# A change to a kernel

A Trainium2 kernel in raw Bass for eight cores. Each change is traced through the code before it is run; then its result is given, and at the end why.

## The inputs

From the reference program:

~~~python
kernel_name = 'mk_lm_tower_d1_tok_ids512_r4_b547d7'
~~~

The reference program's inputs, by name, type and shape, before any split over the cores:

~~~text
x: int32 [32, 512]
L0_tok_emb_weight: float32 [125, 128]
L0_tok_conv_weight: float32 [128, 1, 2]
L0_attn_attention_weights: float32 [128, 128]
L0_ffn_Ins_tk: float32 [1, 16, 128]
L0_ffn_gate_w: float32 [128, 8]
L0_ffn_expert_w: float32 [8, 128, 128]
L0_ffn_expert_b: float32 [8, 128]
L0_ffn_gamma_w: float32 [8, 128]
L0_ffn_beta_w: float32 [8, 128, 128]
L0_ffn_rmod_w: float32 [128, 8]
~~~

## The kernel

This version passes the check below. Parts that the changes do not touch are left out, as marked.

~~~python
import concourse.bass as bass
from concourse import mybir
from contextlib import ExitStack
def tower_kernel(
    nc: bass.Bass,
    tokens: bass.AP,
    emb_weight: bass.AP,
    conv_weight: bass.AP,
    attn_weight: bass.AP,
    instructions: bass.AP,
    gate_weight: bass.AP,
    expert_weight: bass.AP,
# ... lines 13 to 17 left out
):
# ... lines 19 to 23 left out
    AX = mybir.AxisListType
    B, S = tokens.shape
    V, D = emb_weight.shape
    E = gate_weight.shape[1]
    NI = instructions.shape[1]
    P = 128
    J = S // P
    HE = E // 2
    EPS = 1e-5
    QMAX = 127.0
    ROUND = 12582912.0
    COARSE = 16.0
# ... lines 36 to 45 left out
    with ctx:
        def sb(name, shape, dt):
            return ctx.enter_context(nc.sbuf_tensor(name, shape, dt))
        def sem(name):
# ... lines 50 to 56 stand in the diff
        taps_lo = sb("taps_lo", [P, 2], fp16)
        table_hi = sb("table_hi", [P, 2, D], fp16)
# ... lines 59 to 93 left out
        conv_max = sb("conv_max", [P, 1], fp32)
# ... lines 95 to 100 left out
        quant_inv = sb("quant_inv", [P, 2], fp32)
# ... lines 102 to 110 left out
        eps = sb("eps", [P, J], fp32)
# ... lines 112 to 124 left out
        u1 = sets("u1_", [P, J, D + 4], fp32)
        shift1 = sets("shift1_", [P, J], fp32)
        stats1 = sets("stats1_", [P, J, 6], fp32)
        mv1 = sets("mv1_", [P, J, 2], fp32)
        var1 = sets("var1_", [P, J], fp32)
# ... lines 130 to 160 left out
        cpack = sets("cpack", [P, J, 32], fp16)
# ... lines 162 to 170 left out
        ps_y = [bank(f"ps_y{n}") for n in range(2)]
        ps_o = [bank(f"ps_o{n}") for n in range(2)]
        ps_a = bank("ps_a")
        ps_b = bank("ps_b")
        O_STEP = 256
        ps_embed = [ps_a, ps_o[0], ps_o[1], ps_b]
        ps_tokens = [ps_y[0], ps_y[1], ps_y[0], ps_y[1]]
        ps_top = ps_s[0]
        ps_taps = ps_s[1]
        ps_ffn = [ps_b] * (B - 1) + [ps_a]
# ... lines 181 to 184 left out
        loaded = {n: sem(f"loaded_{n}") for n in ("emb", "conv", "attn", "gate", "expert", "bias", "beta", "small")}
        y_loaded = sem("y_loaded")
        out_stored = sem("out_stored")
# ... lines 188 to 193 stand in the diff
        ident16_made = sem("ident16_made")
# ... lines 195 to 200 stand in the diff
        emb_max_mm = sem("emb_max_mm")
        attn_max_found = sem("attn_max_found")
# ... lines 203 to 220 left out
        taps_split = sem("taps_split")
        taps_mm = sem("taps_mm")
        table_ready = sem("table_ready")
# ... lines 224 to 234 left out
        mv1_done = sem("mv1_done")
        var1_done = sem("var1_done")
# ... lines 237 to 292 left out
        def _(sp):
            sp.dma_start(emb[0:112, :], emb_weight[0:112, :]).then_inc(loaded["emb"], 16)
            sp.dma_start(emb[112:V, :], emb_weight[112:V, :]).then_inc(loaded["emb"], 16)
            sp.dma_start(attn_w[:, :], attn_weight).then_inc(loaded["attn"], 16)
            sp.dma_start(gate_w[:, :], gate_weight).then_inc(loaded["gate"], 16)
            sp.dma_start(ins_w[:, :], instructions[0, :, :]).then_inc(loaded["small"], 16)
            sp.dma_start(gamma_w[:, :], gamma_weight).then_inc(loaded["small"], 16)
            sp.dma_start(rmod_w[:, :], rmod_weight).then_inc(loaded["small"], 16)
            sp.dma_start(expert_b[:, :], expert_bias).then_inc(loaded["bias"], 16)
            sp.dma_start(expert_w[:, :, :], expert_weight.rearrange("e l d -> l e d")).then_inc(loaded["expert"], 16)
            sp.dma_start(beta_w[:, :, :], beta_weight.rearrange("e h d -> h e d")).then_inc(loaded["beta"], 16)
            for b in range(B - 1):
                sp.wait_ge(finished[b], J)
                sp.dma_start(out_rows[b, :, :, :], out_sb[b][:, :, :]).then_inc(out_stored, 16)
            for half in range(2):
                js = slice(half * J // 2, (half + 1) * J // 2)
                sp.wait_ge(finished[B - 1], (half + 1) * J // 2)
                sp.dma_start(out_rows[B - 1, :, js, :], out_sb[B - 1][:, js, :]).then_inc(out_stored, 16)
            sp.wait_ge(out_stored, 16 * (B + 1))
        @block.tensor
        def _(pe):
            def keep_warm(bank, count):
                for n in range(count):
                    nc.tensor.matmul(bank[:, 0:256], warm[:, 0:P], warm[:, 0:256], start=True, stop=True)
            def spread_rows(b):
# ... lines 318 to 326 stand in the diff
                nc.tensor.matmul(ps_s[0][:, 0:P], conv_max[:, :].to_broadcast([P, P]), ident[:, :],
                                 start=True, stop=True).then_inc(conv_max_mm, 1)
            def spread_emb_max():
                pe.wait_ge(emb_max_found, 1)
                nc.tensor.matmul(ps_o[1][:, 0:V], emb_max[0:V, :].to_broadcast([V, P]), ident[0:V, 0:V],
                                 start=True, stop=True).then_inc(emb_max_mm, 1)
            def spread_taps():
                pe.wait_ge(taps_split, 1)
                for part, columns in enumerate((taps_hi, taps_lo)):
                    for k in range(2):
                        at = (2 * part + k) * D
                        last = nc.tensor.matmul(ps_s[1][0:V, at:at + D], columns[:, k:k + 1].to_broadcast([P, V]),
# ... lines 339 to 345 stand in the diff
            def spread_weight_max():
                pe.wait_ge(means_out, 2)
                pe.wait_ge(weight_max_found, 2)
                for n in range(2):
                    last = nc.tensor.matmul(ps_y[0][:, n * P:(n + 1) * P],
                                            weight_max[:, n + 1:n + 2].to_broadcast([P, P]), ident[:, :],
                                            start=True, stop=True)
                last.then_inc(weight_max_mm, 1)
            def instruction_means():
# ... lines 355 to 357 left out
                pe.wait_ge(loaded["small"], 48)
                nc.tensor.matmul(ps_y[0][:, 0:P], ins_w[:, :], sixteenth[:, :], start=True, stop=True)\
                  .then_inc(means_mm, 1)
                nc.tensor.transpose(ps_y[1][:, 0:E], gamma_w[:, :], ident[0:E, 0:E]).then_inc(means_mm, 1)
            def mean_products():
                pe.wait_ge(means_out, 2)
                nc.tensor.matmul(ps_y[1][:, 0:E], ins_mean[:, :], rmod_w[:, :], start=True, stop=True)
                nc.tensor.matmul(ps_y[1][:, E:2 * E], ins_mean[:, :], gamma_t[:, :], start=True, stop=True)
                nc.tensor.matmul(ps_y[1][0:E, P:2 * P], gamma_t[:, :], ins_mean[:, :], start=True, stop=True)\
                  .then_inc(means_mm, 1)
            def centre_gate():
                pe.wait_ge(centre_made, 1)
                pe.wait_ge(gam_ready, 1)
                nc.tensor.matmul(ps_y[1][:, 0:E], centre[:, :], gate_w[:, :], start=True, stop=True)\
                  .then_inc(gate_mm, 1)
            def centre_experts(half):
# ... lines 374 to 382 left out
            def bias_products():
# ... lines 384 to 392 left out
            def spread_bias_max():
                pe.wait_ge(bias_max_found, 1)
                nc.tensor.matmul(ps_y[0][:, 0:P], bias_max[:, :].to_broadcast([P, P]), ident[:, :],
                                 start=True, stop=True).then_inc(bias_max_mm, 1)
# ... lines 397 to 450 left out
            def turn_h2(b, half):
# ... lines 452 to 459 left out
                for j in range(half * J // 2, (half + 1) * J // 2):
                    last = nc.tensor.transpose(ps_ffn[b][:, j * P:(j + 1) * P], h2[b][:, j, :], ident[:, :])
                last.then_inc(h2_mm, 1)
            def gate(b):
# ... lines 464 to 466 left out
                for j in range(J):
                    rows = slice(j * P, (j + 1) * P)
                    for n, (h, w) in enumerate(((h2T_hi, gate_hi), (h2T_hi, gate_lo), (h2T_lo, gate_hi))):
                        last = nc.tensor.matmul(ps_ffn[b][:, j * E:(j + 1) * E], h[b][:, rows], w[:, :],
                                                start=(n == 0), stop=(n == 2))
                last.then_inc(g_mm, 1)
            def turn_combine(b):
                pe.wait_ge(consts_made, 1)
                pe.wait_ge(pick_step, (b + 1) * PICK)
                nc.tensor.transpose(ps_ffn[b][:, 0:P // 2].bitcast(fp16),
                                    cpack[b][:, :, :].rearrange("p j c -> p (j c)"), ident16[:, :]).then_inc(ct_mm, 1)
            def bias_rows(b):
# ... lines 479 to 483 left out
            def experts(b, j, half):
# ... lines 485 to 489 left out
                if before is None:
                    pe.wait_ge(tanh_done, B * J)
                elif before >= 0:
# ... lines 493 to 498 left out
                for n, (h, w) in enumerate(((h2T_hi, expert_hi), (h2T_hi, expert_lo), (h2T_lo, expert_hi))):
                    last = nc.tensor.matmul(banks[half][:, :], h[b][:, rows], w[:, es, :],
# ... lines 501 to 629 stand in the diff
                act.wait_ge(tokens_made, 1)
                act.wait_ge(rows_mm, b + 1)
                nc.scalar.activation(off[b][0:V, :], ps_y[b % 2][0:V, :], ACT.Abs, bias=minus_id[0:V, 0:1])\
# ... lines 633 to 636 left out
            def attn_out():
                act.wait_ge(loaded["attn"], 16)
                act.wait_ge(attn_scaled, 1)
                nc.scalar.activation(attn_hi[:, :], attn_w[:, :], ACT.Copy, scale=inv_step[:, 0:1])\
                  .then_inc(attn_hi_done, 1)
            def means_copy():
                act.wait_ge(means_mm, 1)
                nc.scalar.activation(ins_mean[:, :], ps_y[0][:, 0:P], ACT.Copy).then_inc(means_out, 1)
                act.wait_ge(means_mm, 2)
                nc.scalar.activation(gamma_t[:, :], ps_y[1][:, 0:E], ACT.Copy).then_inc(means_out, 1)
# ... lines 647 to 664 left out
            def norm_1(b):
                act.wait_ge(shift1_done[b], 1)
                for j in range(J):
                    nc.scalar.activation(u1[b][:, j, 0:D], h1[b][:, j, :], ACT.Identity,
                                         bias=shift1[b][:, j:j + 1], scale=rstd1[b][:, j:j + 1]).then_inc(u1_done[b], 1)
            def u1_hi(b):
                act.wait_ge(t_mm, b + 1)
                nc.scalar.activation(uT_hi[b][:, :], ps_a[:, :], ACT.Copy, scale=LIFT).then_inc(uthi_done, 1)
            def p_hi(b):
                act.wait_ge(p_mm, b + 1)
                nc.scalar.activation(pT_hi[b][:, :], ps_a[:, :], ACT.Copy, scale=PROJ_SCALE).then_inc(phi_done, 1)
            def tanh(b, t):
# ... lines 677 to 682 left out
            def exp(b, pair):
# ... lines 684 to 688 left out
            def h2_hi(b):
                act.wait_ge(h2_mm, b * 2 + 2)
                nc.scalar.activation(h2T_hi[b][:, :], ps_ffn[b][:, :], ACT.Copy, scale=unscale[:, 3:4])\
                  .then_inc(h2hi_done, 1)
            def gate_exp(b):
                act.wait_ge(route, b * ROUTE + 4)
                nc.scalar.activation(expo[b][:, :, :], below[b][:, :, :], ACT.Exp).then_inc(gexp_done, 1)
            def combine_out(b):
                act.wait_ge(ct_mm, b + 1)
                nc.scalar.activation(cT[b][:, :], ps_ffn[b][:, 0:P // 2].bitcast(fp16), ACT.Copy).then_inc(ct_done, 1)
            def y_out(b, j):
# ... lines 700 to 705 left out
                for n in range(HE):
                    y = y_slot(b, j)[0][1][:, n * D:(n + 1) * D]
                    last = nc.scalar.activation(y_odd[i // 2 % 4][:, i % 2, n, :], y, ACT.Copy,
                                                scale=combine_y[b][:, j, HE + n:HE + n + 1])
                last.then_inc(y_odd_done, 1)
# ... lines 711 to 776 stand in the diff
            y_out(2, 3)
            combine_out(3)
            y_out(3, 0)
            y_out(3, 1)
            y_out(3, 2)
            y_out(3, 3)
        @block.vector
        def _(dve):
            count = [0]
            def link(ins):
                count[0] += 1
                ins.then_inc(dve_setup, 1)
                dve.wait_ge(dve_setup, count[0])
            def powers(cols):
                link(nc.vector.tensor_scalar(step_of[:, cols].bitcast(i32), step_of[:, cols].bitcast(i32),
                                             EXPONENT_BITS, None, ALU.bitwise_and))
                link(nc.vector.reciprocal(inv_step[:, cols], step_of[:, cols]))
            def measure_emb():
                dve.wait_ge(loaded["emb"], 32)
# ... lines 796 to 803 stand in the diff
                nc.vector.tensor_reduce(quant_top[:, 1:2], ps_s[0][:, 0:P], AX.X, ALU.max)
                dve.wait_ge(emb_max_mm, 1)
                link(nc.vector.tensor_reduce(quant_top[:, 0:1], ps_o[1][:, 0:V], AX.X, ALU.max))
# ... lines 807 to 815 stand in the diff
                                               ALU.subtract, ALU.subtract).then_inc(taps_split, 1)
            def quantize_emb():
                nc.vector.tensor_tensor(h_scale[:, :], quant_step[:, 0:1], quant_step[:, 1:2], ALU.mult)
                link(nc.vector.tensor_scalar(emb_q[0:V, :], emb[0:V, :], quant_inv[0:V, 0:1], ROUND,
                                             ALU.mult, ALU.add))
            def make_table():
                dve.wait_ge(taps_mm, 1)
                rows = emb_q[0:V, :].unsqueeze(1).to_broadcast([V, 2, D])
                for part, table in enumerate((table_hi, table_lo)):
                    taps = ps_s[1][0:V, 2 * part * D:2 * (part + 1) * D].rearrange("p (k d) -> p k d", k=2)
                    nc.vector.scalar_tensor_tensor(table[0:V, :, :], rows, ROUND, taps, ALU.subtract, ALU.mult)\
                      .then_inc(table_ready, 1)
            def measure_attn():
                dve.wait_ge(loaded["attn"], 16)
                nc.vector.tensor_reduce(weight_max[:, 0:1], attn_w[:, :], AX.X, ALU.max, apply_absolute_value=True)\
                  .then_inc(attn_max_found, 1)
            def measure_gate():
                dve.wait_ge(loaded["gate"], 16)
                nc.vector.tensor_reduce(weight_max[:, 1:2], gate_w[:, :], AX.X, ALU.max, apply_absolute_value=True)\
                  .then_inc(weight_max_found, 1)
            def measure_experts():
                dve.wait_ge(loaded["expert"], 16)
                nc.vector.tensor_reduce(weight_max[:, 2:3], expert_w[:, :, :], AX.XY, ALU.max,
                                        apply_absolute_value=True).then_inc(weight_max_found, 1)
# ... lines 840 to 847 left out
            def make_scales():
# ... lines 849 to 860 left out
            def split_attn():
                dve.wait_ge(attn_hi_done, 1)
                nc.vector.scalar_tensor_tensor(attn_lo[:, :], attn_w[:, :], inv_step[:, 0:1], attn_hi[:, :],
                                               ALU.mult, ALU.subtract).then_inc(attn_ready, 1)
            def split_gate():
# ... lines 866 to 870 left out
            def take_means():
# ... lines 872 to 877 left out
            def scale_gam():
                dve.wait_ge(scales_ready, 1)
                dve.wait_ge(gam_ready, 1)
                nc.vector.tensor_scalar(gam_y[:, :], gam[:, :], unscale[:, 2:3], None, ALU.mult)\
                  .then_inc(gam_y_ready, 1)
            def measure_bias():
                dve.wait_ge(bias_mm, 1)
                link(nc.vector.tensor_copy(bias_row[:, :], ps_y[0][:, 0:D]))
                nc.vector.tensor_reduce(bias_max[:, :], bias_row[:, :], AX.X, ALU.max, apply_absolute_value=True)\
                  .then_inc(bias_max_found, 1)
            def scale_bias():
# ... lines 889 to 896 left out
            def one_hot(b):
                dve.wait_ge(tokens_made, 1)
                dve.wait_ge(rows_mm, b + 1)
                nc.vector.tensor_scalar(onehot[b][0:V, 1:S + 1], ps_y[b % 2][0:V, :], vocab_id[0:V, 0:1], None,
                                        ALU.is_equal).then_inc(onehot_ready[b], 1)
            def stats_1(b):
                for j in range(J):
                    if b == 0 and j % (J // 2) == 0:
                        dve.wait_ge(h_relu, 1 + 2 * j // J)
                    elif j == 0:
                        dve.wait_ge(h_relu, 2 * b + 2)
                    last = nc.vector.bn_stats(stats1[b][:, j, :], h1[b][:, j, :])
                last.then_inc(st1_done, 1)
            def aggregate_1(b):
                dve.wait_ge(st1_done, b + 1)
                nc.vector.memset(idle[:, b:b + 1], 0.0)
# ... lines 913 to 918 stand in the diff
                                               ALU.mult, ALU.mult).then_inc(shift1_done[b], 1)
            def norm_1_on_vector(b):
                dve.wait_ge(rstd1_done, b + 1)
                for j in range(J):
                    nc.vector.tensor_scalar(u1[b][:, j, 0:D], h1[b][:, j, :], mv1[b][:, j, 0:1], rstd1[b][:, j:j + 1],
                                            ALU.subtract, ALU.mult).then_inc(u1_done[b], 1)
            def u1_lo(b):
                dve.wait_ge(uthi_done, b + 1)
                nc.vector.scalar_tensor_tensor(uT_lo[b][:, :], ps_a[:, :], LIFT, uT_hi[b][:, :],
                                               ALU.mult, ALU.subtract).then_inc(utlo_done, 1)
            def p_lo(b):
                dve.wait_ge(phi_done, b + 1)
                nc.vector.scalar_tensor_tensor(pT_lo[b][:, :], ps_a[:, :], PROJ_SCALE, pT_hi[b][:, :],
                                               ALU.mult, ALU.subtract).then_inc(plo_done, 1)
            def invert_sums(b, half):
                dve.wait_ge(o_mm, b * J + half * 2 + 2)
                nc.vector.reciprocal(inv_z[b][:, half, :], ps_o[half][:, D::O_STEP]).then_inc(invz_done, 1)
            def residual(b, half):
                dve.wait_ge(invz_done, b * 2 + half + 1)
                for n in range(2):
                    last = nc.vector.scalar_tensor_tensor(
# ... lines 940 to 942 left out
            def stats_2(b):
                dve.wait_ge(h2_done, b * 2 + 2)
                for j in range(J):
                    last = nc.vector.bn_stats(stats2[b][:, j, :], h2[b][:, j, :])
                last.then_inc(st2_done, 1)
            def aggregate_2(b):
                dve.wait_ge(st2_done, b + 1)
                nc.vector.memset(idle[:, B + b:B + b + 1], 0.0)
                for j in range(J):
                    last = nc.vector.bn_aggr(mv2[b][:, j, :], stats2[b][:, j, :])
                last.then_inc(mv2_done, 1)
            def h2_lo(b):
                dve.wait_ge(h2hi_done, b + 1)
                nc.vector.scalar_tensor_tensor(h2T_lo[b][:, :], ps_ffn[b][:, :], unscale[:, 3:4], h2T_hi[b][:, :],
                                               ALU.mult, ALU.subtract).then_inc(h2lo_done, 1)
            def routing(b, n):
# ... lines 959 to 964 left out
                if n == 1:
                    dve.wait_ge(g_mm, b + 1)
                    dve.wait_ge(gate_scaled, b + 1)
                    ins = nc.vector.tensor_tensor(routed("gated", b),
                                                  ps_ffn[b][:, 0:J * E].rearrange("p (j e) -> p j e", j=J),
                                                  over(gate_scale[b][:, :]), ALU.mult)
                elif n == 2:
                    ins = nc.vector.tensor_tensor(routed("logits", b), routed("gated", b), every_tile(router_gamma[:, :]),
# ... lines 973 to 975 left out
                elif n == 4:
                    ins = nc.vector.tensor_tensor(below[b][:, :, :], routed("logits", b), over(top1[b][:, :]),
# ... lines 978 to 997 left out
                elif n == 12:
                    ins = nc.vector.tensor_tensor(routed("rank2", b), routed("tied2", b), first_wins[:, :, :], ALU.mult)
                elif n == 13:
                    ins = nc.vector.tensor_reduce(best2[b][:, :], routed("rank2", b), AX.X, ALU.max)
                else:
                    ins = nc.vector.tensor_tensor(routed("pick2", b), routed("rank2", b), over(best2[b][:, :]),
                                                  ALU.is_equal)
                ins.then_inc(route, 1)
            def softmax_sum(b):
                dve.wait_ge(gexp_done, b + 1)
                nc.vector.tensor_reduce(expo_sum[b][:, :], expo[b][:, :, :], AX.X, ALU.add).then_inc(zsum_done, 1)
            def softmax_inv(b):
                dve.wait_ge(zsum_done, b + 1)
                nc.vector.reciprocal(expo_inv[b][:, :], expo_sum[b][:, :]).then_inc(inv_done, 1)
            def combine_weights(b, n):
                if n > 1:
                    dve.wait_ge(pick_step, b * PICK + n - 1)
                if n == 1:
                    dve.wait_ge(route, (b + 1) * ROUTE)
                    ins = nc.vector.tensor_tensor(routed("picks", b), pick1[b][:, :, :], routed("pick2", b), ALU.add)
                elif n == 2:
                    dve.wait_ge(prob_step, (b + 1) * PROB)
                    ins = nc.vector.tensor_tensor(combine_y[b][:, :, :], routed("picks", b), prob_y[b][:, :, :],
                                                  ALU.mult)
                elif n == 3:
                    ins = nc.vector.tensor_tensor(
# ... lines 1024 to 1026 left out
                elif n == 4:
                    ins = nc.vector.tensor_tensor(routed("combine", b), routed("picks", b), prob_lift[b][:, :, :],
                                                  ALU.mult)
                else:
                    ins = nc.vector.tensor_tensor(cpack[b][:, :, E:2 * E], routed("combine", b), cpack[b][:, :, 0:E],
                                                  ALU.subtract)
                ins.then_inc(pick_step, 1)
            def start_acc(b):
                dve.wait_ge(b_mm, b + 1)
                nc.vector.scalar_tensor_tensor(acc[b][:, :, :].rearrange("p j d -> p (j d)"), ps_ffn[b][:, :],
                                               unscale[:, 4:5], h2[b][:, :, :].rearrange("p j d -> p (j d)"),
                                               ALU.mult, ALU.add).then_inc(acc_init, 1)
            def add_expert(b, j, e):
# ... lines 1040 to 1044 left out
                nc.vector.scalar_tensor_tensor(acc[b][:, j, :], y_slot(b, j)[0][0][:, e * D:(e + 1) * D],
                                               combine_y[b][:, j, e:e + 1], acc[b][:, j, :],
                                               ALU.mult, ALU.add).then_inc(acc_step[j % 2], 1)
            def finish(b, j, tiles):
# ... lines 1049 to 1052 left out
                dve.wait_ge(odd_added, i + tiles)
                nc.vector.tensor_tensor(out_sb[b][:, js, :], acc[b][:, js, :],
# ... lines 1055 to 1064 stand in the diff
            measure_attn()
            make_table()
# ... lines 1067 to 1138 stand in the diff
            add_expert(0, 1, 1)
# ... lines 1140 to 1286 stand in the diff
            count = [0]
            def link(ins):
                count[0] += 1
                ins.then_inc(pool_setup, 1)
                pool.wait_ge(pool_setup, count[0])
            def make_consts():
                link(nc.gpsimd.memset(ident[:, :], 0.0))
                nc.gpsimd.affine_select(out=ident[:, :], in_=ident[:, :], compare_op=ALU.not_equal, fill=1.0, base=0,
                                        pattern=[[-1, P]], channel_multiplier=1).then_inc(ident_made, 1)
                pool.wait_ge(ident_made, 1)
                nc.gpsimd.tensor_copy(ident16[:, :], ident[:, :]).then_inc(ident16_made, 1)
                nc.gpsimd.iota(vocab_id[:, :], pattern=[[0, 1]], base=0, channel_multiplier=1,
# ... lines 1299 to 1301 left out
                for b in range(B):
                    last = nc.gpsimd.memset(onehot[b][:, 0:1], 0.0)
                last.then_inc(tokens_made, 1)
# ... lines 1305 to 1310 left out
                nc.gpsimd.memset(eps[:, :], EPS)
# ... lines 1312 to 1315 left out
                link(nc.gpsimd.memset(own_column[:, :], 0.0))
                nc.gpsimd.affine_select(out=own_column[:, :], in_=own_column[:, :], compare_op=ALU.not_equal,
                                        fill=1.0, base=0, pattern=[[0, P // E], [-1, E]], channel_multiplier=1)
                nc.gpsimd.affine_select(out=lo_rows[:, :, :], in_=lo_rows[:, :, :], compare_op=ALU.not_equal,
# ... lines 1320 to 1333 stand in the diff
                nc.gpsimd.tensor_copy(mean_of[:, :].rearrange("p (e c) -> p e c", e=E)[:, :, 0:P:E],
                                      ins_mean[:, :].rearrange("p (e c) -> p e c", e=E)).then_inc(mean_masked, 1)
# ... lines 1336 to 1340 left out
            def split_bias():
# ... lines 1342 to 1344 left out
                link(nc.gpsimd.tensor_tensor(bias_hi[:, :], bias_row[:, :], lift_bias, ALU.mult))
                link(nc.gpsimd.tensor_tensor(bias_taken[:, :], bias_hi[:, :], minus_lo[:, :].to_broadcast([P, D]),
                                             ALU.mult))
                link(nc.gpsimd.tensor_tensor(bias_part[:, :], bias_lifted[:, :], bias_taken[:, :], ALU.add))
                nc.gpsimd.tensor_tensor(bias_blocks[:, :, :], bias_part[:, :].unsqueeze(1).to_broadcast([P, J, D]),
# ... lines 1350 to 1357 stand in the diff
            def rstd_2(b):
                pool.wait_ge(mv2_done, b + 1)
                nc.gpsimd.tensor_tensor(var2[b][:, :], mv2[b][:, :, 1], eps[:, :], ALU.add).then_inc(var2_done, 1)
# ... lines 1361 to 1370 left out
            def probabilities(b):
# ... lines 1372 to 1388 left out
            def add_odd(b, j, tiles):
# ... lines 1390 to 1399 left out
                nc.gpsimd.tensor_tensor(odd_sum[pair % 4][:, j % 2:j % 2 + tiles, :], halves[:, :, 0, :],
                                        halves[:, :, 1, :], ALU.add).then_inc(odd_added, tiles)
            def finish_on_pool(b, j, tiles):
# ... lines 1403 to 1407 left out
                nc.gpsimd.tensor_tensor(out_sb[b][:, js, :], acc[b][:, js, :],
                                        odd_sum[i // 2 % 4][:, j % 2:j % 2 + tiles, :], ALU.add)\
                  .then_inc(finished[b], tiles)
            make_consts()
            rstd_1(0)
# ... lines 1413 to 1439 stand in the diff
_WEIGHTS = ['L0_tok_emb_weight', 'L0_tok_conv_weight', 'L0_attn_attention_weights', 'L0_ffn_Ins_tk', 'L0_ffn_gate_w',
# ... lines 1441 to 1463 left out
~~~

## The check

Each version is built for the chip and then run in the instruction-level simulator with its race detector on. The run must end, and the outputs must be finite and agree with the reference within bounds. A version can fail by a data race, a semaphore race, a deadlock, NaN or inf, wrong values, a read of memory that it has not written, or a refusal by the build. The simulator fills memory that was never written with NaN and refuses most reads of bytes that still belong to an earlier tile. The race detector takes semaphore waits and drains, with what follows from them, as order. Queue order serves between TensorE's matmuls and transposes, except in the row-tile case below; on another engine it does not order a compute instruction's write after an earlier compute instruction's read, whatever the distance. It also counts as data races, when nothing orders them, two engines on one PSUM bank and 32-partition quadrant, reads included; two matmuls from different row tiles of one tiling mode into one bank and quadrant; and two Pool instructions in which different Q7 cores both read or both write the same 16 partitions, the cores being counted from each operand's start partition. A wait on an engine's compute instruction covers its earlier compute instructions. Most reads of SBUF or PSUM bytes last written under another tensor's name are refused, padding included.

## Change 1, to the kernel above

~~~diff
--- before.py
+++ after.py
@@ -50,7 +50,8 @@
             return ctx.enter_context(nc.semaphore(name))
         emb = sb("emb", [P, D], fp32)
         emb_q = sb("emb_q", [P, D], fp32)
-        conv = sb("conv", [P, 2], fp32)
+        conv = sb("conv", [1, D * 2], fp32)
+        one = sb("one", [1, 1], fp32)
         taps_round = sb("taps_round", [P, 2], fp32)
         taps_coarse = sb("taps_coarse", [P, 2], fp32)
         taps_hi = sb("taps_hi", [P, 2], fp16)
@@ -188,6 +189,7 @@
         warm_made = sem("warm_made")
         ident_made = sem("ident_made")
         tokens_made = sem("tokens_made")
+        masks_made = sem("masks_made")
         consts_made = sem("consts_made")
         pool_setup = sem("pool_setup")
         dve_setup = sem("dve_setup")
@@ -195,6 +197,8 @@
         sixteenth_made = sem("sixteenth_made")
         rows_made = sem("rows_made")
         rows_mm = sem("rows_mm")
+        one_made = sem("one_made")
+        conv_mm = sem("conv_mm")
         conv_max_found = sem("conv_max_found")
         conv_max_mm = sem("conv_max_mm")
         emb_max_found = sem("emb_max_found")
@@ -318,9 +322,17 @@
                 pe.wait_ge(ident16_made, 1)
                 if b >= 2:
                     pe.wait_ge(onehot_ready[b - 2], 1)
+                elif b == 1:
+                    pe.wait_ge(taps_split, 1)
                 pe.wait_ge(rows_made, 1)
                 nc.tensor.matmul(ps_y[b % 2][0:V, :], ident16[0:B, b:b + 1].to_broadcast([B, V]), y_row[:, :],
                                  start=True, stop=True).then_inc(rows_mm, 1)
+            def turn_conv():
+                pe.wait_ge(one_made, 1)
+                pe.wait_ge(loaded["conv"], 16)
+                for k in range(2):
+                    last = nc.tensor.matmul(ps_y[1][:, k:k + 1], conv[:, k:2 * D:2], one[:, :], start=True, stop=True)
+                last.then_inc(conv_mm, 1)
             def spread_conv_max():
                 pe.wait_ge(ident_made, 1)
                 pe.wait_ge(conv_max_found, 1)
@@ -339,7 +351,7 @@
                                                 ident16[:, :], start=True, stop=True)
                 last.then_inc(taps_mm, 1)
             def spread_attn_max():
-                pe.wait_ge(table_ready, 1)
+                pe.wait_ge(taps_split, 1)
                 pe.wait_ge(attn_max_found, 1)
                 nc.tensor.matmul(ps_s[0][:, 0:P], weight_max[:, 0:1].to_broadcast([P, P]), ident[:, :],
                                  start=True, stop=True).then_inc(attn_max_mm, 1)
@@ -501,129 +513,128 @@
                                             start=(n == 0), stop=(n == 2))
                 last.then_inc(y_odd_mm if half else y_even_mm, 1)
             pe.wait_ge(warm_made, 1)
-            keep_warm(ps_b, 11)
+            keep_warm(ps_b, 6)
+            turn_conv()
+            keep_warm(ps_b, 2)
             spread_conv_max()
-            keep_warm(ps_b, 2)
+            spread_emb_max()
             spread_rows(0)
+            keep_warm(ps_b, 4)
+            spread_taps()
+            spread_rows(1)
             keep_warm(ps_b, 1)
-            spread_emb_max()
-            spread_rows(1)
-            keep_warm(ps_b, 6)
-            spread_taps()
-            keep_warm(ps_b, 6)
+            embed(0)
             spread_attn_max()
-            embed(0)
             spread_rows(2)
-            keep_warm(ps_b, 2)
             embed(1)
             spread_rows(3)
             keep_warm(ps_b, 8)
+            turn_u1(0)
             embed(2)
-            turn_u1(0)
-            instruction_means()
+            project(0)
             embed(3)
-            project(0)
-            mean_products()
-            spread_weight_max()
             scores(0, 0)
             scores(0, 1)
             turn_u1(1)
+            instruction_means()
             scores(0, 2)
             scores(0, 3)
-            centre_gate()
-            centre_experts(0)
-            centre_experts(1)
             project(1)
+            spread_weight_max()
+            mean_products()
             attend(0, 0)
             attend(0, 1)
+            centre_experts(0)
+            centre_gate()
+            turn_u1(2)
             attend(0, 2)
             attend(0, 3)
             scores(1, 0)
             scores(1, 1)
-            turn_u1(2)
+            centre_experts(1)
+            bias_products()
             turn_h2(0, 0)
             turn_h2(0, 1)
+            project(2)
+            spread_bias_max()
             scores(1, 2)
             scores(1, 3)
-            project(2)
             gate(0)
-            bias_products()
+            experts(0, 0, 0)
+            turn_u1(3)
             scores(2, 0)
-            scores(2, 1)
-            spread_bias_max()
+            experts(0, 0, 1)
             attend(1, 0)
             attend(1, 1)
             attend(1, 2)
+            turn_combine(0)
             attend(1, 3)
-            turn_u1(3)
-            turn_combine(0)
-            scores(2, 2)
             bias_rows(0)
-            scores(2, 3)
-            experts(0, 0, 0)
+            scores(2, 1)
             project(3)
             turn_h2(1, 0)
             turn_h2(1, 1)
-            experts(0, 0, 1)
+            scores(2, 2)
+            scores(2, 3)
+            experts(0, 1, 1)
             experts(0, 1, 0)
             scores(3, 0)
             scores(3, 1)
             gate(1)
+            attend(2, 0)
+            attend(2, 1)
+            experts(0, 2, 0)
             scores(3, 2)
             scores(3, 3)
-            experts(0, 2, 0)
-            attend(2, 0)
-            attend(2, 1)
             attend(2, 2)
             attend(2, 3)
-            experts(0, 1, 1)
             turn_combine(1)
+            experts(0, 3, 0)
+            bias_rows(1)
             attend(3, 0)
-            bias_rows(1)
-            experts(0, 3, 0)
             attend(3, 1)
             turn_h2(2, 0)
             turn_h2(2, 1)
+            experts(0, 2, 1)
+            experts(1, 0, 0)
+            experts(1, 1, 0)
+            gate(2)
+            experts(0, 3, 1)
             attend(3, 2)
             attend(3, 3)
-            gate(2)
-            experts(0, 2, 1)
-            experts(1, 0, 0)
+            experts(1, 2, 0)
             turn_h2(3, 0)
             turn_h2(3, 1)
-            experts(0, 3, 1)
-            experts(1, 1, 0)
-            experts(1, 2, 0)
             experts(1, 0, 1)
             experts(1, 1, 1)
+            experts(1, 3, 0)
+            experts(1, 2, 1)
             gate(3)
-            experts(1, 2, 1)
-            experts(1, 3, 0)
             experts(1, 3, 1)
+            experts(2, 0, 0)
             turn_combine(2)
             experts(2, 0, 1)
             bias_rows(2)
-            experts(2, 0, 0)
+            experts(2, 1, 1)
             experts(2, 1, 0)
-            experts(2, 1, 1)
             experts(2, 2, 1)
+            experts(2, 3, 1)
             experts(2, 2, 0)
-            experts(2, 3, 1)
             experts(2, 3, 0)
+            experts(3, 0, 1)
             turn_combine(3)
-            experts(3, 0, 1)
             experts(3, 1, 1)
             bias_rows(3)
             experts(3, 0, 0)
             experts(3, 1, 0)
             experts(3, 2, 1)
+            experts(3, 3, 1)
             experts(3, 2, 0)
-            experts(3, 3, 1)
             experts(3, 3, 0)
         @block.scalar
         def _(act):
+            act.dma_start(conv[:, :], conv_weight.rearrange("d o k -> o (d k)")).then_inc(loaded["conv"], 16)
             act.dma_start(y[:, :], tokens).then_inc(y_loaded, 16)
-            act.dma_start(conv[:, :], conv_weight.rearrange("d o k -> d (o k)")).then_inc(loaded["conv"], 16)
             act.wait_ge(warm_made, 1)
             nc.scalar.activation(tables_in[:, :], warm[:, 0:1], ACT.Tanh)
             def one_hot_on_scalar(b):
@@ -711,66 +722,67 @@
             one_hot_on_scalar(0)
             one_hot_on_scalar(1)
             relu(0)
+            attn_out()
             relu(1)
-            attn_out()
             u1_hi(0)
             relu(2)
+            p_hi(0)
             relu(3)
-            means_copy()
-            p_hi(0)
             tanh(0, 0)
             tanh(0, 1)
             u1_hi(1)
-            exp(0, 0)
             tanh(0, 2)
             tanh(0, 3)
+            means_copy()
+            exp(0, 0)
+            p_hi(1)
             exp(0, 1)
+            norm_1(1)
+            norm_1(2)
             experts_hi(0)
+            u1_hi(2)
+            norm_1(3)
+            tanh(1, 0)
             experts_hi(1)
-            p_hi(1)
-            norm_1(2)
-            tanh(1, 0)
             tanh(1, 1)
-            u1_hi(2)
             h2_hi(0)
+            p_hi(2)
+            exp(1, 0)
             tanh(1, 2)
-            exp(1, 0)
-            p_hi(2)
             tanh(1, 3)
+            gate_exp(0)
             exp(1, 1)
-            gate_exp(0)
-            norm_1(3)
             tanh(2, 0)
+            u1_hi(3)
+            y_out(0, 0)
+            combine_out(0)
             tanh(2, 1)
-            exp(2, 0)
-            combine_out(0)
-            u1_hi(3)
+            p_hi(3)
+            h2_hi(1)
             tanh(2, 2)
             tanh(2, 3)
-            p_hi(3)
-            h2_hi(1)
+            exp(2, 0)
             exp(2, 1)
             tanh(3, 0)
             tanh(3, 1)
+            gate_exp(1)
+            y_out(0, 1)
             exp(3, 0)
-            gate_exp(1)
             tanh(3, 2)
             tanh(3, 3)
             exp(3, 1)
-            y_out(0, 0)
             combine_out(1)
-            y_out(0, 1)
             h2_hi(2)
             y_out(0, 2)
+            y_out(0, 3)
+            gate_exp(2)
             h2_hi(3)
-            gate_exp(2)
-            y_out(0, 3)
             y_out(1, 0)
             y_out(1, 1)
             y_out(1, 2)
+            y_out(1, 3)
             gate_exp(3)
             combine_out(2)
-            y_out(1, 3)
             y_out(2, 0)
             y_out(2, 1)
             y_out(2, 2)
@@ -796,8 +808,8 @@
                 nc.vector.tensor_reduce(emb_max[0:V, :], emb[0:V, :], AX.X, ALU.max, apply_absolute_value=True)\
                   .then_inc(emb_max_found, 1)
             def measure_conv():
-                dve.wait_ge(loaded["conv"], 16)
-                nc.vector.tensor_reduce(conv_max[:, :], conv[:, :], AX.X, ALU.max, apply_absolute_value=True)\
+                dve.wait_ge(conv_mm, 1)
+                nc.vector.tensor_reduce(conv_max[:, :], ps_y[1][:, 0:2], AX.X, ALU.max, apply_absolute_value=True)\
                   .then_inc(conv_max_found, 1)
             def quant_steps():
                 dve.wait_ge(conv_max_mm, 1)
@@ -807,9 +819,9 @@
                 link(nc.vector.tensor_scalar(quant_step[:, :], quant_top[:, :], 1.0 / QMAX, None, ALU.mult))
                 link(nc.vector.reciprocal(quant_inv[:, :], quant_step[:, :]))
             def split_taps():
-                nc.vector.tensor_scalar(taps_coarse[:, :], conv[:, :], quant_inv[:, 1:2], COARSE * ROUND,
+                nc.vector.tensor_scalar(taps_coarse[:, :], ps_y[1][:, 0:2], quant_inv[:, 1:2], COARSE * ROUND,
                                         ALU.mult, ALU.add)
-                link(nc.vector.tensor_scalar(taps_round[:, :], conv[:, :], quant_inv[:, 1:2], ROUND,
+                link(nc.vector.tensor_scalar(taps_round[:, :], ps_y[1][:, 0:2], quant_inv[:, 1:2], ROUND,
                                              ALU.mult, ALU.add))
                 link(nc.vector.tensor_scalar(taps_hi[:, :], taps_coarse[:, :], COARSE * ROUND, None, ALU.subtract))
                 nc.vector.scalar_tensor_tensor(taps_lo[:, :], taps_round[:, :], ROUND, taps_hi[:, :],
@@ -913,6 +925,9 @@
                 for j in range(J):
                     last = nc.vector.bn_aggr(mv1[b][:, j, :], stats1[b][:, j, :])
                 last.then_inc(mv1_done, 1)
+                if b == 0:
+                    dve.wait_ge(mv1_done, 1)
+                    nc.vector.tensor_scalar(var1[0][:, :], mv1[0][:, :, 1], EPS, None, ALU.add).then_inc(var1_done, 1)
             def shift_1(b):
                 dve.wait_ge(rstd1_done, b + 1)
                 nc.vector.scalar_tensor_tensor(shift1[b][:, :], mv1[b][:, :, 0], -1.0, rstd1[b][:, :],
@@ -1055,10 +1070,10 @@
                                         odd_sum[i // 2 % 4][:, j % 2:j % 2 + tiles, :], ALU.add)\
                   .then_inc(finished[b], tiles)
             nc.vector.memset(warm[:, :], 0.0).then_inc(warm_made, 1)
+            nc.vector.memset(one[:, :], 1.0).then_inc(one_made, 1)
             nc.vector.memset(mean_of[:, :], 0.0).then_inc(mean_cleared, 1)
             measure_conv()
             measure_emb()
-            measure_gate()
             quant_steps()
             split_taps()
             quantize_emb()
@@ -1067,72 +1082,73 @@
             scale_attn()
             stats_1(0)
             aggregate_1(0)
+            split_attn()
             one_hot(2)
             one_hot(3)
             norm_1_on_vector(0)
             stats_1(1)
-            split_attn()
+            aggregate_1(1)
+            measure_gate()
             u1_lo(0)
             measure_experts()
-            aggregate_1(1)
             p_lo(0)
-            take_means()
-            norm_1_on_vector(1)
-            make_scales()
-            scale_gam()
-            split_gate()
-            u1_lo(1)
             stats_1(2)
             aggregate_1(2)
             stats_1(3)
+            aggregate_1(3)
+            shift_1(1)
             shift_1(2)
-            aggregate_1(3)
+            u1_lo(1)
+            shift_1(3)
+            make_scales()
+            take_means()
+            scale_gam()
+            p_lo(1)
             invert_sums(0, 0)
+            split_gate()
             residual(0, 0)
-            p_lo(1)
+            u1_lo(2)
             invert_sums(0, 1)
-            shift_1(3)
             residual(0, 1)
             stats_2(0)
             aggregate_2(0)
-            u1_lo(2)
+            measure_bias()
             h2_lo(0)
+            scale_bias()
+            p_lo(2)
             routing(0, 1)
             routing(0, 2)
             routing(0, 3)
             routing(0, 4)
             routing(0, 5)
             routing(0, 6)
-            p_lo(2)
             routing(0, 7)
+            softmax_sum(0)
             routing(0, 8)
+            softmax_inv(0)
             routing(0, 9)
             routing(0, 10)
             routing(0, 11)
-            measure_bias()
             routing(0, 12)
-            softmax_sum(0)
-            softmax_inv(0)
-            scale_bias()
-            invert_sums(1, 0)
             routing(0, 13)
-            residual(1, 0)
             routing(0, 14)
             combine_weights(0, 1)
             combine_weights(0, 2)
             combine_weights(0, 3)
             combine_weights(0, 4)
             combine_weights(0, 5)
+            u1_lo(3)
+            invert_sums(1, 0)
+            residual(1, 0)
             invert_sums(1, 1)
+            start_acc(0)
             residual(1, 1)
-            stats_2(1)
-            u1_lo(3)
-            start_acc(0)
             add_expert(0, 0, 0)
             add_expert(0, 0, 1)
             add_expert(0, 0, 2)
+            p_lo(3)
             add_expert(0, 0, 3)
-            p_lo(3)
+            stats_2(1)
             aggregate_2(1)
             h2_lo(1)
             add_expert(0, 1, 0)
@@ -1140,147 +1156,142 @@
             add_expert(0, 1, 2)
             routing(1, 1)
             routing(1, 2)
-            add_expert(0, 1, 3)
             routing(1, 3)
             routing(1, 4)
             routing(1, 5)
+            add_expert(0, 1, 3)
             routing(1, 6)
+            softmax_sum(1)
             routing(1, 7)
+            softmax_inv(1)
             routing(1, 8)
             routing(1, 9)
-            softmax_sum(1)
-            softmax_inv(1)
             routing(1, 10)
             routing(1, 11)
             routing(1, 12)
+            invert_sums(2, 0)
             routing(1, 13)
             routing(1, 14)
+            add_expert(0, 2, 0)
             combine_weights(1, 1)
-            add_expert(0, 2, 0)
             add_expert(0, 2, 1)
             combine_weights(1, 2)
-            invert_sums(2, 0)
+            add_expert(0, 2, 2)
+            combine_weights(1, 3)
+            add_expert(0, 2, 3)
+            combine_weights(1, 4)
+            combine_weights(1, 5)
             residual(2, 0)
-            combine_weights(1, 3)
-            combine_weights(1, 4)
-            add_expert(0, 2, 2)
-            add_expert(0, 2, 3)
-            combine_weights(1, 5)
             invert_sums(2, 1)
             residual(2, 1)
-            stats_2(2)
-            aggregate_2(2)
-            start_acc(1)
             add_expert(0, 3, 0)
             add_expert(0, 3, 1)
+            start_acc(1)
             add_expert(0, 3, 2)
+            stats_2(2)
             add_expert(0, 3, 3)
             invert_sums(3, 0)
+            aggregate_2(2)
+            h2_lo(2)
             residual(3, 0)
-            h2_lo(2)
-            invert_sums(3, 1)
-            residual(3, 1)
+            add_expert(1, 0, 0)
+            add_expert(1, 1, 0)
             routing(2, 1)
-            stats_2(3)
+            add_expert(1, 0, 1)
             routing(2, 2)
-            add_expert(1, 0, 0)
+            add_expert(1, 1, 1)
             routing(2, 3)
-            aggregate_2(3)
-            add_expert(1, 0, 1)
+            add_expert(1, 0, 2)
+            add_expert(1, 1, 2)
             routing(2, 4)
             routing(2, 5)
-            add_expert(1, 0, 2)
+            add_expert(1, 0, 3)
             routing(2, 6)
-            add_expert(1, 0, 3)
+            add_expert(1, 1, 3)
+            softmax_sum(2)
             routing(2, 7)
-            softmax_sum(2)
+            invert_sums(3, 1)
+            softmax_inv(2)
             routing(2, 8)
-            h2_lo(3)
-            softmax_inv(2)
+            residual(3, 1)
             routing(2, 9)
             add_expert(1, 2, 0)
             routing(2, 10)
-            add_expert(1, 1, 0)
+            stats_2(3)
+            add_expert(1, 2, 1)
+            aggregate_2(3)
             routing(2, 11)
-            add_expert(1, 1, 1)
+            add_expert(1, 2, 2)
             routing(2, 12)
-            add_expert(1, 2, 1)
+            h2_lo(3)
             routing(2, 13)
-            add_expert(1, 1, 2)
+            add_expert(1, 2, 3)
             routing(2, 14)
+            add_expert(1, 3, 0)
             routing(3, 1)
             combine_weights(2, 1)
-            add_expert(1, 1, 3)
             routing(3, 2)
             combine_weights(2, 2)
             routing(3, 3)
-            add_expert(1, 2, 2)
+            combine_weights(2, 3)
             routing(3, 4)
             routing(3, 5)
-            combine_weights(2, 3)
+            combine_weights(2, 4)
             routing(3, 6)
-            combine_weights(2, 4)
-            add_expert(1, 3, 0)
             combine_weights(2, 5)
             routing(3, 7)
             add_expert(1, 3, 1)
-            add_expert(1, 2, 3)
+            routing(3, 8)
             add_expert(1, 3, 2)
-            routing(3, 8)
             softmax_sum(3)
+            routing(3, 9)
             add_expert(1, 3, 3)
+            routing(3, 10)
+            start_acc(2)
             softmax_inv(3)
-            start_acc(2)
-            routing(3, 9)
+            routing(3, 11)
             add_expert(2, 0, 0)
-            routing(3, 10)
+            routing(3, 12)
             add_expert(2, 0, 1)
-            routing(3, 11)
-            add_expert(2, 0, 2)
-            routing(3, 12)
-            add_expert(2, 0, 3)
             routing(3, 13)
             add_expert(2, 1, 0)
+            add_expert(2, 0, 2)
+            add_expert(2, 1, 1)
+            add_expert(2, 0, 3)
             routing(3, 14)
-            add_expert(2, 1, 1)
+            add_expert(2, 1, 2)
             combine_weights(3, 1)
-            add_expert(2, 1, 2)
+            add_expert(2, 1, 3)
             combine_weights(3, 2)
-            add_expert(2, 1, 3)
+            add_expert(2, 2, 0)
             combine_weights(3, 3)
+            add_expert(2, 2, 1)
             combine_weights(3, 4)
-            add_expert(2, 2, 0)
+            add_expert(2, 3, 0)
             combine_weights(3, 5)
-            add_expert(2, 2, 1)
-            add_expert(2, 3, 0)
+            add_expert(2, 3, 1)
             add_expert(2, 2, 2)
-            add_expert(2, 3, 1)
+            add_expert(2, 3, 2)
             add_expert(2, 2, 3)
-            add_expert(2, 3, 2)
             add_expert(2, 3, 3)
             start_acc(3)
             add_expert(3, 0, 0)
-            finish(1, 0, 2)
             add_expert(3, 0, 1)
             add_expert(3, 1, 0)
             add_expert(3, 0, 2)
+            add_expert(3, 1, 1)
             add_expert(3, 0, 3)
-            finish(1, 2, 2)
-            finish(2, 0, 2)
-            add_expert(3, 1, 1)
             add_expert(3, 1, 2)
+            add_expert(3, 1, 3)
             add_expert(3, 2, 0)
-            add_expert(3, 1, 3)
             add_expert(3, 2, 1)
-            finish(2, 2, 2)
-            finish(3, 0, 2)
             add_expert(3, 3, 0)
             add_expert(3, 2, 2)
             add_expert(3, 3, 1)
+            add_expert(3, 3, 2)
             add_expert(3, 2, 3)
-            add_expert(3, 3, 2)
+            add_expert(3, 3, 3)
             finish(3, 2, 1)
-            add_expert(3, 3, 3)
             finish(3, 3, 1)
         @block.gpsimd
         def _(pool):
@@ -1320,14 +1331,15 @@
                                         fill=-1.0, base=-16, pattern=[[-32, J], [-1, 16]], channel_multiplier=1)
                 nc.gpsimd.iota(first_wins[:, :, :], pattern=[[0, J], [-1, E]], base=E, channel_multiplier=0,
                                allow_small_or_imprecise_dtypes=True)
-                for b in range(B):
-                    nc.gpsimd.memset(cpack[b][:, :, :], 0.0)
-                    nc.gpsimd.memset(u1[b][:, :, D:D + 4], 1.0)
                 link(nc.gpsimd.affine_select(out=in_block[:, :], in_=in_block[:, :], compare_op=ALU.is_ge, fill=0.0,
                                              base=0, pattern=[[-32, J]], channel_multiplier=1))
                 nc.gpsimd.affine_select(out=in_block[:, :], in_=in_block[:, :], compare_op=ALU.is_ge, fill=0.0,
-                                        base=31, pattern=[[32, J]], channel_multiplier=-1).then_inc(consts_made, 1)
-                pool.wait_ge(consts_made, 1)
+                                        base=31, pattern=[[32, J]], channel_multiplier=-1).then_inc(masks_made, 1)
+                pool.wait_ge(masks_made, 1)
+                for b in range(B):
+                    nc.gpsimd.memset(cpack[b][:, :, :], 0.0)
+                    last = nc.gpsimd.memset(u1[b][:, :, D:D + 4], 1.0)
+                last.then_inc(consts_made, 1)
             def mask_means():
                 pool.wait_ge(mean_cleared, 1)
                 pool.wait_ge(means_out, 1)
@@ -1350,8 +1362,9 @@
                                         in_block[:, :].unsqueeze(2).to_broadcast([P, J, D]), ALU.mult)\
                   .then_inc(bias_ready, 1)
             def rstd_1(b):
-                pool.wait_ge(mv1_done, b + 1)
-                nc.gpsimd.tensor_tensor(var1[b][:, :], mv1[b][:, :, 1], eps[:, :], ALU.add).then_inc(var1_done, 1)
+                if b > 0:
+                    pool.wait_ge(mv1_done, b + 1)
+                    nc.gpsimd.tensor_tensor(var1[b][:, :], mv1[b][:, :, 1], eps[:, :], ALU.add).then_inc(var1_done, 1)
                 pool.wait_ge(var1_done, b + 1)
                 nc.gpsimd.tensor_tensor(rstd1[b][:, :], var1[b][:, :], minus_half[:, :], ALU.pow)\
                   .then_inc(rstd1_done, 1)
@@ -1413,27 +1426,32 @@
             rstd_1(1)
             rstd_1(2)
             rstd_1(3)
+            mask_means()
             experts_lo(0)
             experts_lo(1)
-            mask_means()
+            split_bias()
             rstd_2(0)
             probabilities(0)
-            split_bias()
             rstd_2(1)
             probabilities(1)
-            rstd_2(2)
             add_odd(0, 0, 2)
             finish_on_pool(0, 0, 2)
+            rstd_2(2)
+            add_odd(0, 2, 2)
+            probabilities(2)
             rstd_2(3)
-            probabilities(2)
-            add_odd(0, 2, 2)
             finish_on_pool(0, 2, 2)
             add_odd(1, 0, 2)
+            add_odd(1, 2, 2)
             probabilities(3)
-            add_odd(1, 2, 2)
+            finish_on_pool(1, 0, 2)
             add_odd(2, 0, 2)
+            finish_on_pool(1, 2, 2)
             add_odd(2, 2, 2)
+            finish_on_pool(2, 0, 2)
             add_odd(3, 0, 2)
+            finish_on_pool(2, 2, 2)
+            finish_on_pool(3, 0, 2)
             add_odd(3, 2, 1)
             add_odd(3, 3, 1)
 _CORES = 8
~~~

### Trace

1. Hunks in order.
 - `conv` becomes `[1, D * 2]` and `one` `[1, 1]` is new. Semaphores `masks_made`, `one_made` and `conv_mm` are new.
 - PE: `spread_rows(1)` waits on `taps_split`. `turn_conv` writes `ps_y[1][:, 0:2]`. `spread_attn_max` waits on `taps_split` instead of `table_ready`. The PE schedule is reordered.
 - ACT: the conv DMA is flattened and issued first. The ACT schedule is reordered, and `norm_1(1)` is added.
 - DVE: `measure_conv` and `split_taps` read `ps_y[1]`. `aggregate_1(0)` writes `var1[0]`. `one` gets a memset. The DVE schedule is reordered, `norm_1_on_vector(1)` is removed, `shift_1(1)` is added, and six `finish` calls are removed.
 - Pool: `consts_made` moves after the `cpack` and `u1` memsets, and `masks_made` takes its old place. `rstd_1(0)` skips the add. The schedule is reordered with five more `finish_on_pool` calls.

2. Operands of `turn_conv`. `conv[:, k:2 * D:2]` is [1, 128] for k=0 and k=1, and `one[:, :]` is [1, 1], so the output is [128, 1] at column k. The DMA `"d o k -> o (d k)"` puts tap k of row d at 2d+k, which matches the stride of 2. Does the second `start=True` destroy column 0? The Trainium skill's PSUM page says `first_mm` clears bits and not data, so column 0 stays. `conv` is covered by `pe.wait_ge(loaded["conv"], 16)` and `one` by `one_made`.

3. Lifetime of `ps_y[1]`. DVE reads it in `measure_conv` after `conv_mm`, and twice in `split_taps`. The next writer is `spread_rows(1)`, which has `pe.wait_ge(taps_split, 1)`. `taps_split` is incremented by a DVE instruction behind both linked reads. In between PE writes only `ps_b`, `ps_s[0]`, `ps_o[1]`, `ps_y[0]` and `ps_s[1]`. No conflict remains on that bank.

4. `spread_attn_max` overwrites `ps_s[0]`. Its earlier reader is `quant_top[:, 1:2]` in `quant_steps`, which precedes `taps_split` on DVE with links in between. The table's taps lie in `ps_s[1]`, another bank. The weaker wait is enough.

5. `var1_done` for b=0. DVE now increments it once in `aggregate_1(0)`, after `dve.wait_ge(mv1_done, 1)`. Pool increments it for b=1..3, each add behind `mv1_done` of b+1, and those are later than the first. `pool.wait_ge(var1_done, 1)` can be met only by the DVE add: Pool's next increment follows that wait in its own queue. The count holds.

6. Start of the schedule, as a walk over the queues.
 - PE reaches `embed(0)`, `spread_attn_max`, `spread_rows(2)`, `embed(1)`, `spread_rows(3)`, `keep_warm`, `turn_u1(0)`.
 - DVE runs `scale_attn`, `stats_1(0)`, `aggregate_1(0)`, `split_attn`, `one_hot(2)`, `one_hot(3)`, `norm_1_on_vector(0)`.
 - ACT runs `relu(0)`, `attn_out`, `relu(1)`, `u1_hi(0)`.
 - `split_attn` needs `attn_hi_done`; `attn_out` needs `attn_scaled`, whose maximum comes from PE's `spread_attn_max`, and that stands behind `embed(0)` only. `u1[0]` comes from DVE, so `turn_u1(0)` can run and `u1_hi(0)` proceeds. No cycle shows here.

7. Next stretch. PE: `embed(2)`, `project(0)`, `embed(3)`, `scores(0, 0)`, `scores(0, 1)`, `turn_u1(1)`. ACT: `relu(2)`, `p_hi(0)`, `relu(3)`, `tanh(0, 0)`, `tanh(0, 1)`, `u1_hi(1)`. DVE: `stats_1(1)`, `aggregate_1(1)`, `measure_gate`, `u1_lo(0)`, `measure_experts`, `p_lo(0)`, `stats_1(2)`, `aggregate_1(2)`, `stats_1(3)`, `aggregate_1(3)`, `shift_1(1)`. `p_hi(0)` waits on `p_mm` 1 from `project(0)`, which has only `embed(2)` ahead. `relu(3)` follows `embed(3)`. All of these can proceed, up to ACT's `u1_hi(1)`.

8. Who writes `u1[1][:, :, 0:D]` now? Before the change DVE did, through `norm_1_on_vector(1)`, deleted with `-            norm_1_on_vector(1)`. The only writer left is ACT's `norm_1(1)`, which also holds the only increments of `u1_done[1]`. The DVE, ACT and Pool schedules are fully printed, and no other `norm_1` or `norm_1_on_vector` call names b=1.

9. Where does `norm_1(1)` stand in the ACT queue? The new list reads `tanh(0, 0)`, `tanh(0, 1)`, `u1_hi(1)`, `tanh(0, 2)`, `tanh(0, 3)`, `means_copy()`, `exp(0, 0)`, `p_hi(1)`, `exp(0, 1)`, `norm_1(1)`. So `u1_hi(1)` and `p_hi(1)` are both ahead of it. `u1_hi(1)` starts with `act.wait_ge(t_mm, b + 1)`, that is `t_mm >= 2`.

10. Can `t_mm` reach 2 without `norm_1(1)`? The body of `turn_u1` is left out. `t_mm` counts turns: b=0 waits for 1, b=1 for 2, so the second count is due from `turn_u1(1)`. That turns `u1[1]`, and the semaphore that announces `u1[1]` is `u1_done[1]`. With its wait, PE stops at `turn_u1(1)` with `u1_done[1]` at 0. ACT's in-order queue stops at `u1_hi(1)` with `t_mm` at 1. `norm_1(1)` is never issued. `shift_1(1)` on DVE does run, but it only releases `norm_1(1)` and cannot move ACT. The cycle is ACT `u1_hi(1)` → PE `turn_u1(1)` → ACT `norm_1(1)`, behind `u1_hi(1)`.

11. Does the same hold for b=2 and b=3? `norm_1(2)` precedes `u1_hi(2)`, and `norm_1(3)` precedes `u1_hi(3)`. Only b=1 is inverted.

12. Remaining places, briefly. Pool's `consts_made` now comes after all the `cpack` and `u1` pad memsets, so waiters on it are covered further than before. The removed `finish(1..3, ...)` calls correspond to `finish_on_pool(1, 0, 2)`, `(1, 2, 2)`, `(2, 0, 2)`, `(2, 2, 2)` and `(3, 0, 2)`, so `finished[b]` still reaches J=4 on paper. These lie behind the block in step 10.

13. Weighing. The new PSUM path for the conv taps closes. The inversion in step 10 holds on every schedule, because a queue cannot pass its own wait. If the unseen `turn_u1` had no wait on `u1_done`, a read of unwritten `u1[1]` would come instead, but the per-b semaphore speaks against that. The forecast is a hang, with ACT at `u1_hi(1)` and PE at `turn_u1(1)`.

Verdict before the run: it deadlocks (chance of passing: 3 in 100).

### Result

The version deadlocked.

~~~text
DeadlockException: Deadlock detected!
simulate(): machine quiescent with 38 timeline(s) still parked — deadlock:
  core 0 I-1104: parked on SemWait { wait: SyncWait { sync_type: semaphore, id: 175, ant_name: Some("uthi_done"), wait_mode: sem_ge_imm, wait_value: Some(2), wait_reg: None }, receive_overhead_ns: 7 }
  core 0 I-1643: parked on SemWait { wait: SyncWait { sync_type: semaphore, id: 136, ant_name: Some("means_out"), wait_mode: sem_ge_imm, wait_value: Some(1), wait_reg: None }, receive_overhead_ns: 35 }
[cut]
~~~

## Trying a fix

Step 10 found it. `uthi_done` 2 is wanted by work behind ACT's blocked `u1_hi(1)`, such as `u1_lo(1)`; `means_out` 1, by Pool's `mask_means()`, comes from `means_copy()`, also behind it. `norm_1(1)` must come after `relu(3)`, which feeds `shift_1(1)`, and before `u1_hi(1)`.

~~~diff
--- before.py
+++ after.py
@@ -731,4 +731,5 @@
             tanh(0, 0)
             tanh(0, 1)
+            norm_1(1)
             u1_hi(1)
             tanh(0, 2)
@@ -738,5 +739,4 @@
             p_hi(1)
             exp(0, 1)
-            norm_1(1)
             norm_1(2)
             experts_hi(0)
~~~

`shift_1(1)` follows `stats_1(3)` and `p_lo(0)` on DVE, which need only `relu(3)`, `u1_hi(0)` and `p_hi(0)` from ACT, all ahead of the new place. `u1_done[1]` then rises before `u1_hi(1)` waits, still once per tile. The printed queues show no later cycle. The risk is a second fault in the heavily reordered schedules, whose waits in `experts` and `centre_experts` are partly left out. Chance of passing: 85 in 100.

The patched version passed the check.

The pass confirms that moving `norm_1(1)` ends the hang: a cure that gives up nothing of the change (the patched version was not run on a chip). `tanh(0, 2)` now queues behind its wait; by the printed queues a place before `tanh(0, 0)`, after `relu(3)`, would also do (not run). "`relu(3)`, which feeds `shift_1(1)`" is wrong: it feeds `stats_1(3)`, queued ahead. "need only" omits `attn_out()`, for which DVE's `split_attn()` waits.

## Why change 1 failed

The rule is program order against waits: an engine's queue cannot pass its own wait. It comes from the code; the Trainium skill's TensorE page states that the ScalarE queue is strict FIFO. Before the change `norm_1_on_vector(1)` filled `u1[1]` on DVE, so no wait on ACT's queue stood ahead of its writer. A chip would hang too (not run): the skill's page on debugging hangs names unsatisfiable semaphore waits as a cause.

The trace in hindsight. Steps 8 to 10 decided it. Step 10 rested on the left-out body of `turn_u1`; the pass of the patched version, in which only the place of `norm_1(1)` differs, supports it. The result settles step 13's doubt about an unwritten read in favour of a hang.

Step 1 is false: "six `finish` calls are removed". Five are: (1, 0, 2), (1, 2, 2), (2, 0, 2), (2, 2, 2) and (3, 0, 2), matching the five Pool calls.

Step 6 is loose: "stands behind `embed(0)` only" holds only from where its walk starts. `spread_taps()`, `spread_rows(1)` and earlier calls also precede `spread_attn_max()` on PE.

Step 7 is false where it says "All of these can proceed, up to ACT's `u1_hi(1)`": its PE list ends with `turn_u1(1)`, which step 10 finds blocked.

Step 12 is false where it says that waiters on `consts_made` are "covered further than before". Before the change the `cpack` and `u1` memsets already stood ahead of the instruction that increments `consts_made`, and a wait on an engine's compute instruction covers its earlier compute instructions. For the same reason step 1's "moves after" misleads: the memsets moved behind the masks, and `consts_made` went with them.

To carry over. When a producer moves from one engine's queue to another's, check that its new place comes before every wait on that queue that depends, directly or through other engines, on its output.
